# A change to a kernel

A Trainium2 kernel in raw Bass. Each change is traced through the code before it is run; then its result is given, and at the end why.

## The inputs

From the reference program:

~~~python
kernel_name = 'mk_perceiver_d1_seqx_r2_772d72'
~~~

The reference program's inputs, by name, type and shape:

~~~text
x: float32 [16, 64, 1024]
ctx_512: float32 [16, 1601, 256]
L0_xattn_Wq: float32 [1024, 1024]
L0_xattn_Wkv_expand: float32 [2048, 256]
L0_xattn_Wout: float32 [1024, 1024]
L0_attn_Wq: float32 [1024, 1024]
L0_attn_bq: float32 [1024]
L0_attn_Wk: float32 [1024, 1024]
L0_attn_bk: float32 [1024]
L0_attn_Wv: float32 [1024, 1024]
L0_attn_bv: float32 [1024]
L0_attn_Wo: float32 [1024, 1024]
L0_attn_bo: float32 [1024]
L0_ffn_W0: float32 [4096, 1024]
L0_ffn_bias0: float32 [4096]
L0_ffn_W1: float32 [1024, 4096]
L0_ffn_bias1: float32 [1024]
~~~

## The kernel

This version passes the check below. Parts that the changes do not touch are left out, as marked.

~~~python
from contextlib import ExitStack
import numpy as np
import concourse.bass as bass
from concourse import mybir
F32 = mybir.dt.float32
F32R = mybir.dt.float32r
F16 = mybir.dt.float16
ALU = mybir.AluOpType
ACT = mybir.ActivationFunctionType
AX = mybir.AxisListType
P = 128
BATCHES, SEQ, HIDDEN = 16, 64, 1024
CTX = 256
FFN = 4096
HEAD_DIM = 64
LN_EPS = 1e-5
MASKED = -3.0e38
KB = HIDDEN // P
CKB = CTX // P
PAIRS = HIDDEN // (2 * HEAD_DIM)
TOKENS = BATCHES * SEQ // 2
TT = TOKENS // P
HB = BATCHES // 2
FB = FFN // P
FKB = FB // KB
SLOTS = 4
STAGES = [("cross", 0), ("cross", 1), ("self", 0), ("self", 1), ("ffn", 0), ("ffn", 1)]
ATTN_STAGES = 4
# ... lines 29 to 35 stand in the diff
def pair_product(i, p, which):
    return products_before(i) + 3 * p + which
def o_product(i, j):
    return products_before(i) + 3 * PAIRS + j
# ... lines 40 to 53 stand in the diff
    n = 0
    for k in range(i):
        kind = STAGES[k][0]
        if kind == "cross":
            n += 2 + (PAIRS if s < 2 else 0)
        elif kind == "self":
# ... lines 60 to 63 left out
def o_slot_use(i, j):
    kind = STAGES[i][0]
# ... lines 66 to 68 left out
def build(nc, x, ctxT, xWq, xWkv, xWo, sWq, sWk, sWv, sWo, fW, bq, bk, bv, bo, b0, b1, out):
    with ExitStack() as stack:
        def sb(name, shape, dt):
            return stack.enter_context(nc.sbuf_tensor(name, shape, dt))
        def psum(name, cols=512):
            return stack.enter_context(nc.psum_tensor(name, [P, cols], F32))
        def sem(name):
            return stack.enter_context(nc.semaphore(name))
        res = sb("res", [P, 2, TT, HIDDEN], F32)
        xn_hi = sb("xn_hi", [P, 2, KB, TOKENS], F32R)
        low = sb("low", [P, 4, KB, TOKENS], F32R)
        xn_lo = [low[:, 0], low[:, 3]]
# ... lines 81 to 91 left out
        v_hi = sb("v_hi", [P, TT, P], F32R)
        v_lo = sb("v_lo", [P, TT, P], F32R)
        probs = sb("probs", [P, HB, SEQ], F32)
        pd_hi = sb("pd_hi", [P, TT, 2, 2, SEQ], F32R)
# ... lines 96 to 101 stand in the diff
        ident16 = sb("ident16", [P, P], F16)
        mask = sb("mask", [P, SEQ], F32)
        bq_sb, bk_sb, bv_sb, bo_sb, b1_sb = (sb(n, [P, KB], F32) for n in ("bq_sb", "bk_sb", "bv_sb", "bo_sb", "b1_sb"))
        b0_sb = sb("b0_sb", [P, FB], F32)
        stats = sb("stats", [P, TT, 2, 6], F32)
        mv = sb("mv", [P, TT, 2], F32)
        var_eps = sb("var_eps", [P, TT], F32)
        rstd = sb("rstd", [P, TT], F32)
        minus_half = sb("minus_half", [P, TT], F32)
# ... lines 111 to 114 left out
        bank_t = [psum("bank_t0"), psum("bank_t1")]
        bank_s = psum("bank_s")
        bank_av = psum("bank_av", 2 * TOKENS)
        x_landed = [sem(f"x_landed{n}") for n in range(2 * TT)]
        ctx_landed, bias_landed = sem("ctx_landed"), sem("bias_landed")
        landed = [sem(f"landed{s}") for s in range(SLOTS)]
        hi_done = [sem(f"hi_done{s}") for s in range(SLOTS)]
        ready = [sem(f"ready{s}") for s in range(SLOTS)]
        ctx_hi_done, ctx_ready = sem("ctx_hi_done"), sem("ctx_ready")
# ... lines 124 to 131 stand in the diff
        at_hi_done = sem("at_hi_done")
# ... lines 133 to 138 stand in the diff
        pd_cleared = sem("pd_cleared")
        stored = sem("stored")
        START = 1
        def wait(eng, s, value):
            if not (isinstance(value, int) and value <= 0):
                eng.wait_ge(s, value)
        def pair_tiles(i):
            return [(0, 0), (1, 2)] if STAGES[i][0] == "cross" else [(0, 0), (1, 1), (2, 2)]
        def pair_source(i, p, s):
            if STAGES[i][0] == "cross":
                return (xWq, xWkv)[s][bass.ds(p, 1)]
# ... lines 150 to 157 stand in the diff
            slots = {w: s for s, w in pair_tiles(i)}
            if which not in slots:
                return None
            s = slots[which]
            if isinstance(p, int) and p == PAIRS - 1:
                j = next(j for j in range(4) if o_slot(kind, j) == s)
                return o_tile(i, j)
            return s, slot_uses_before(i, s) + p + 1, pair_source(i, p + 1, s), tile_cols(i, s)
        def o_tile(i, j):
            kind = STAGES[i][0]
# ... lines 168 to 170 left out
        def first_tile(i, s):
            if i == len(STAGES):
                return None
            if STAGES[i][0] == "ffn":
                return s, slot_uses_before(i, s), fW[s:s + 1], KB
            if s in [t[0] for t in pair_tiles(i)]:
                return s, slot_uses_before(i, s), pair_source(i, 0, s), tile_cols(i, s)
            return None
# ... lines 179 to 182 left out
        def after_ffn(i, j):
            if isinstance(j, int) and j >= FFN_TILES - 4:
                return first_tile(i + 1, j % 4)
            s = j[1] if isinstance(j, tuple) else j % 4
            at = j[0] if isinstance(j, tuple) else j
            use = slot_uses_before(i, s) + (j[2] if isinstance(j, tuple) else j // 4) + 1
            return s, use, fW[bass.ds(at + 4, 1)], KB
        @block.sync
        def _(sp):
            def load(tile):
                if tile is None:
                    return
                s, use, src, blocks = tile
                sp.wait_ge(ready[s], use + START)
# ... lines 197 to 207 stand in the diff
            for i in range(ATTN_STAGES):
                for p in [0]:
                    for w in range(3):
                        load(after_pair(i, 0, w))
                    for tile in early_o_tiles(i):
                        load(tile)
                with sp.Fori(1, PAIRS - 1) as p:
# ... lines 215 to 223 left out
            for i in range(ATTN_STAGES, len(STAGES)):
                half = STAGES[i][1]
                def store(o, r):
                    sp.wait_ge(res_done, (i - ATTN_STAGES) * KB + r + 1)
                    for t in range(TT):
                        sp.dma_start(out[half, t, :, bass.ds(o * P, P)],
                                     res[:, half, t, bass.ds(o * P, P)]).then_inc(stored, 16)
# ... lines 231 to 239 left out
                for s in range(SLOTS):
                    load(after_ffn(i, FFN_TILES - 4 + s))
                for o in range(KB - 2, KB):
                    store(o, o)
            sp.wait_ge(stored, 16 * 2 * KB * TT)
        @block.scalar
# ... lines 246 to 252 stand in the diff
                s, use, _, blocks = tile
                act.wait_ge(landed[s], 16 * (use + 1))
                wait(act, products, freed)
                nc.scalar.activation(w_hi[:, s, 0:blocks, :], raw[:, s, 0:blocks, :], ACT.Copy).then_inc(hi_done[s], 1)
            def round_ctx(n):
                act.wait_ge(ctx_landed, 16 * (n + 1))
                nc.scalar.activation(ctx_hi[:], ctx_raw[:], ACT.Copy).then_inc(ctx_hi_done, 1)
# ... lines 260 to 263 left out
            def take_pair(i, p, *between):
# ... lines 265 to 270 left out
                wait(act, s_full, PAIRS * i + p)
# ... lines 272 to 276 left out
                if not isinstance(p, int) or p > 0:
                    act.wait_ge(t_full[0], pair_t_uses(i, p))
                evacuate(vT[:], pj[2][:], bv_sb[:, col] if self_attn else None).then_inc(pj_taken[2], 1)
                round_tile(after_pair(i, p, 2), pair_product(i, p, 2) + 1)
            def exp_pair(i, p):
                scale = HEAD_DIM ** -0.5 if STAGES[i][0] == "cross" else 1.0 / 4.0
                act.wait_ge(s_taken, PAIRS * i + p + 1 + START)
                nc.scalar.activation(probs[:], probs[:], ACT.Exp, scale=scale).then_inc(exp_done, 1)
            def values_hi(i, p):
                wait(act, av_full, PAIRS * i + p)
                act.wait_ge(t_full[0], pair_t_uses(i, p) + 1)
                nc.scalar.activation(v_hi[:].rearrange("p t d -> p (t d)"), bank_t[0][:], ACT.Copy).then_inc(v_hi_done, 1)
            def probs_hi(i, p):
                act.wait_ge(t_full[1], pair_t_uses(i, p) + 1)
                for b in range(2):
                    rows = slice(SEQ * b, SEQ * (b + 1))
                    nc.scalar.activation(pd_hi[rows, :, :, b, :], bank_t[1][rows].rearrange("p (t h q) -> p t h q", t=TT, h=2),
                                         ACT.Copy).then_inc(pd_hi_done, 1)
            def attn_hi(i, p):
                act.wait_ge(av_full, PAIRS * i + p + 1)
                for h in range(2):
                    head = slice(HEAD_DIM * h, HEAD_DIM * (h + 1))
# ... lines 299 to 333 stand in the diff
                probs_hi(i, PAIRS - 1)
                attn_hi(i, PAIRS - 1)
                for j in range(KB):
                    b = O_BANKS[j]
                    act.wait_ge(products, o_product(i, j) + 1)
                    act.wait_ge(t_full[j % 2], o_t_uses(i, j))
                    evacuate(o_T[j % 2][:], pj[b][:], bo_sb[:, j:j + 1] if STAGES[i][0] == "self" else None).then_inc(pj_taken[b], 1)
# ... lines 341 to 343 left out
            for i in range(ATTN_STAGES, len(STAGES)):
                before = products_before(i)
                gelus = (i - ATTN_STAGES) * FB
                def gelu(j, s):
                    act.wait_ge(products, before + j + 1)
                    wait(act, hidden_done, gelus + j - 1)
                    nc.scalar.activation(gel[:, s % 2, :], pj[s % 2][:], ACT.Gelu, bias=b0_sb[:, bass.ds(j, 1)]).then_inc(gel_done, 1)
                def first_group():
                    for s in range(SLOTS):
                        gelu(s, s)
# ... lines 354 to 361 stand in the diff
                def take_out(o, b, tiles):
                    for s in range(SLOTS):
                        act.wait_ge(products, o * 4 + (before + FB + s + 1))
                        if s == SLOTS - 1:
                            act.wait_ge(t_full[b], ffn_t_uses(i, 0) + o_half(o, b))
                            nc.scalar.activation(e_T[:, b, :], pj[b][:], ACT.Identity, bias=b1_sb[:, bass.ds(o, 1)]).then_inc(e_done, 1)
                        round_tile(tiles[s], o * 4 + (before + FB + s + 1))
# ... lines 369 to 377 left out
        def lower(engine, eng, tile):
            if tile is None:
                return
            s, use, _, blocks = tile
            eng.wait_ge(hi_done[s], use + 1)
            engine.tensor_tensor(w_lo[:, s, 0:blocks, :], raw[:, s, 0:blocks, :], w_hi[:, s, 0:blocks, :].bitcast(F32),
                                 ALU.subtract).then_inc(ready[s], 1)
        @block.gpsimd
        def _(pool):
            nc.gpsimd.memset(minus_half[:], -0.5).then_inc(const_set, 1)
            nc.gpsimd.memset(ident[:], 0.0).then_inc(const_set, 1)
            nc.gpsimd.memset(mask[:], 0.0).then_inc(const_set, 1)
            pool.wait_ge(const_set, 3)
            nc.gpsimd.affine_select(out=ident[:], in_=ident[:], compare_op=ALU.not_equal, fill=1.0, base=0,
                                    pattern=[[-1, P]], channel_multiplier=1).then_inc(const_set, 1)
            pool.wait_ge(const_set, 4)
            nc.gpsimd.tensor_copy(ident16[:], ident[:]).then_inc(const_done, 1)
            def lower_ctx(n):
# ... lines 396 to 406 stand in the diff
                nc.gpsimd.affine_select(out=mask[part], in_=mask[part], compare_op=ALU.is_ge, fill=MASKED, base=0,
                                        pattern=[[-1, SEQ]], channel_multiplier=1).then_inc(const_done, 1)
# ... lines 409 to 419 stand in the diff
                with pool.Fori(1, PAIRS - 1) as p:
                    for w in range(3):
                        lower(nc.gpsimd, pool, after_pair(i, p, w))
                for w in range(3):
                    lower(nc.gpsimd, pool, after_pair(i, PAIRS - 1, w))
                for j in range(KB):
# ... lines 426 to 480 stand in the diff
                self_attn = STAGES[i][0] == "self"
                n = PAIRS * i + p
                t_uses = pair_t_uses(i, p)
                scores = bank_s[:].rearrange("p (b k) -> p b k", b=HB)
                dve.wait_ge(s_full, n + 1)
                dve.wait_ge(t_full[1], t_uses)
                if not self_attn:
                    if isinstance(n, int) and n == 0:
                        dve.wait_ge(const_done, 3)
                    nc.vector.tensor_tensor(probs[:], scores, mask[:].unsqueeze(1).to_broadcast([P, HB, SEQ]),
                                            ALU.add).then_inc(soft_step, 1)
                    dve.wait_ge(soft_step, soft_steps(i, p, 1))
                    scores = probs[:]
                k = 0 if self_attn else 1
                nc.vector.tensor_reduce(row_max[:], scores, AX.X, ALU.max).then_inc(soft_step, 1)
                dve.wait_ge(soft_step, soft_steps(i, p, k + 1))
                nc.vector.tensor_tensor(probs[:], scores, by_batch(row_max[:]), ALU.subtract).then_inc(s_taken, 1)
# ... lines 498 to 505 left out
            def values_lo(i, p):
                dve.wait_ge(v_hi_done, PAIRS * i + p + 1)
                nc.vector.tensor_tensor(v_lo[:].rearrange("p t d -> p (t d)"), bank_t[0][:],
                                        v_hi[:].rearrange("p t d -> p (t d)").bitcast(F32), ALU.subtract).then_inc(t_taken[0], 1)
            def probs_lo(i, p):
                for b in range(2):
                    rows = slice(SEQ * b, SEQ * (b + 1))
                    dve.wait_ge(pd_hi_done, (PAIRS * i + p) * 2 + (b + 1))
                    last = nc.vector.tensor_tensor(pd_lo[rows, :, :, b, :],
                                                   bank_t[1][rows].rearrange("p (t h q) -> p t h q", t=TT, h=2),
                                                   pd_hi[rows, :, :, b, :].bitcast(F32), ALU.subtract)
                last.then_inc(t_taken[1], 1)
            def attn_lo(i, p):
                at = bass.ds(p, 1)
                for h in range(2):
                    head = slice(HEAD_DIM * h, HEAD_DIM * (h + 1))
                    dve.wait_ge(at_hi_done, (PAIRS * i + p) * 2 + (h + 1))
                    last = nc.vector.tensor_tensor(at_lo[head, at, :].rearrange("p a (t q) -> p (a t) q", t=TT),
                                                   bank_av[head].rearrange("p (t h q) -> p t h q", t=TT, h=2)[:, :, h, :],
                                                   at_hi[head, at, :].rearrange("p a (t q) -> p (a t) q", t=TT).bitcast(F32),
                                                   ALU.subtract)
                last.then_inc(av_taken, 1)
            def soft_steps(i, p, k):
# ... lines 529 to 544 stand in the diff
                    dve.wait_ge(t_full[g], o_t_uses(i, j) + 1)
                    here = res[:, half, :, j * P:(j + 1) * P]
                    nc.vector.tensor_tensor(here, here, bank_t[g][:].rearrange("p (t f) -> p t f", t=TT),
                                            ALU.add).then_inc(t_taken[g], 1)
                for g in range(2):
                    dve.wait_ge(t_taken[g], o_t_uses(i, KB - 1) + 1)
            for i in range(ATTN_STAGES, len(STAGES)):
                half = STAGES[i][1]
                gelus = (i - ATTN_STAGES) * FB
# ... lines 554 to 564 stand in the diff
                        lower(nc.vector, dve, after_ffn(i, (g * 4 + s, s, g)))
                def add_out(o, b, half_o):
                    dve.wait_ge(t_full[b], half_o + (ffn_t_uses(i, 0) + 1))
                    here = res[:, half, :, bass.ds(o * P, P)]
                    nc.vector.tensor_tensor(here, here, bank_t[b][:, 0:256].bitcast(F16).rearrange("p (t f) -> p t f", t=TT),
                                            ALU.add).then_inc(res_done, 1)
                def out_step(o, tiles, add):
# ... lines 572 to 586 left out
        def _(pe):
# ... lines 588 to 590 left out
            def accumulate(bank, terms, start=True, stop=True):
                for n, (lhs, rhs) in enumerate(terms):
                    last = nc.tensor.matmul(bank[:], lhs, rhs, start=start and n == 0, stop=stop and n == len(terms) - 1)
# ... lines 594 to 601 left out
            def project(i, p, which, *between):
                kind, half = STAGES[i]
                pe.wait_ge(pj_taken[which], bank_uses_before(i, which) + p + START)
                s = which if kind == "self" else min(which, 1)
                if which == 0 or kind == "self" or which == 1:
                    tile_ready(s, slot_uses_before(i, s) + p)
                if kind == "cross" and which:
                    blocks, hi, lo = range(CKB * (which - 1), CKB * which), ctx_hi, ctx_lo
                else:
                    blocks, hi, lo = range(KB), xn_hi[:, half], xn_lo[half]
                cuts = [0, *(block for block, _ in between), len(blocks)]
                for n, (first, end) in enumerate(zip(cuts, cuts[1:])):
                    if n:
                        between[n - 1][1]()
                    if first < end:
                        terms = list(exact(s, blocks[first:end], hi[:, first:end], lo[:, first:end]))
                        last = accumulate(pj[which], terms, start=first == 0, stop=end == len(blocks))
                last.then_inc(products, 1)
            def scores_inputs(i, p):
                n = PAIRS * i + p
                pe.wait_ge(pj_taken[0], bank_uses_before(i, 0) + p + 1 + START)
                pe.wait_ge(pj_taken[1], bank_uses_before(i, 1) + p + 1 + START)
                pe.wait_ge(s_taken, n + START)
            def scores():
                for b in range(HB):
                    cols = slice(SEQ * b, SEQ * (b + 1))
                    for h in range(2):
# ... lines 629 to 635 stand in the diff
                    cols = slice(t * P, (t + 1) * P)
                    last = nc.tensor.transpose(bank_t[0][:, cols], vT[:, cols], ident[:])
                last.then_inc(t_full[0], 1)
            def transpose_probs(i, p):
                pe.wait_ge(probs_ready, PAIRS * i + p + 1)
                pe.wait_ge(t_taken[1], pair_t_uses(i, p))
                flat = probs[:].rearrange("p b k -> p (b k)")
                for t in range(TT):
                    cols = slice(t * P, (t + 1) * P)
                    last = nc.tensor.transpose(bank_t[1][:, cols], flat[:, cols], ident[:])
                last.then_inc(t_full[1], 1)
            def weigh_values(i, p):
                if isinstance(i, int) and i == 0 and isinstance(p, int):
                    pe.wait_ge(pd_cleared, 2)
                pe.wait_ge(t_taken[0], pair_t_uses(i, p) + 1)
                pe.wait_ge(t_taken[1], pair_t_uses(i, p) + 1)
                pe.wait_ge(av_taken, PAIRS * i + p + START)
                for t in range(TT):
                    terms = [(v[:, t, :], pd[:, t].rearrange("p h b q -> p (h b q)"))
# ... lines 655 to 699 stand in the diff
                    s, b = o_slot(kind, j), O_BANKS[j]
                    if start:
                        pe.wait_ge(pj_taken[b], bank_uses_before(i, b) + PAIRS + j // 3 + START)
                        tile_ready(s, o_slot_use(i, j))
                    terms = list(exact(s, blocks, at_hi[:, blocks.start:blocks.stop], at_lo[:, blocks.start:blocks.stop]))
                    return accumulate(pj[b], terms, start, stop)
                def open_tiles(*parts):
                    for j, first, end in parts:
# ... lines 708 to 713 stand in the diff
                transpose_probs(i, last)
                pe.wait_ge(av_taken, PAIRS * i + last + START)
                open_tiles((1, 2, 7), (0, 6, 7))
                weigh_values(i, last)
                open_tiles((2, 0, 7))
                pe.wait_ge(av_taken, PAIRS * i + last + 1 + START)
                def transpose_o(j):
                    g, b = j % 2, O_BANKS[j]
                    pe.wait_ge(pj_taken[b], bank_uses_before(i, b) + PAIRS + j // 3 + 1 + START)
                    pe.wait_ge(t_taken[g], o_t_uses(i, j))
                    for t in range(TT):
                        cols = slice(t * P, (t + 1) * P)
                        done = nc.tensor.transpose(bank_t[g][:, cols], o_T[g][:, cols], ident[:])
                    done.then_inc(t_full[g], 1)
                for j in range(KB):
                    if j < 3:
                        o_part(j, range(KB - 1, KB), False, True).then_inc(products, 1)
                    else:
# ... lines 732 to 744 stand in the diff
                            pe.wait_ge(gel_done, g * 4 + (n * FB + s - 1))
                        elif isinstance(g, int):
                            if n == 0:
                                pe.wait_ge(pj_taken[b], bank_base + START)
                            else:
                                pe.wait_ge(e_done, n * KB)
                        else:
                            pe.wait_ge(gel_done, g * 4 + (n * FB + s - 1))
# ... lines 753 to 758 stand in the diff
                        pe.wait_ge(hidden_done, (n + 1) * FB)
                    else:
                        pe.wait_ge(e_done, o + (n * KB - 1))
                    for s in range(SLOTS):
                        tile_ready(s, o + (slot_uses_before(i, s) + FB // 4))
                        terms = [(w[:, s, k, :], hidden[:, s * KB + k, :]) for k in range(KB) for w in (w_hi, w_lo)]
                        accumulate(pj[b], terms, start=s == 0, stop=s == SLOTS - 1).then_inc(products, 1)
                        if s == 0 and before is not None:
                            transpose_e(before, 1 - b)
# ... lines 768 to 774 stand in the diff
                    for t in range(TT):
# ... lines 776 to 785 stand in the diff
                with pe.Fori(1, KB // 2) as g:
                    ffn_down(g * 2, 0, g * 2 - 1)
                    ffn_down(g * 2 + 1, 1, g * 2)
# ... lines 789 to 823 left out
~~~

## The check

Each version is built for the chip and then run in the instruction-level simulator with its race detector on. The run must end, and the outputs must be finite and agree with the reference within bounds. A version can fail by a data race, a semaphore race, a deadlock, NaN or inf, wrong values, a read of memory that it has not written, or a refusal by the build. The simulator fills memory that was never written with NaN and refuses most reads of bytes that still belong to an earlier tile. The race detector takes semaphore waits and drains, with what follows from them, as order. Queue order serves between TensorE's matmuls and transposes, except in the row-tile case below; on another engine it does not order a compute instruction's write after an earlier compute instruction's read, whatever the distance. It also counts as data races, when nothing orders them, two engines on one PSUM bank and 32-partition quadrant, reads included; two matmuls from different row tiles of one tiling mode into one bank and quadrant; and two Pool instructions in which different Q7 cores both read or both write the same 16 partitions, the cores being counted from each operand's start partition. A wait on an engine's compute instruction covers its earlier compute instructions. Most reads of SBUF or PSUM bytes last written under another tensor's name are refused, padding included.

## Change 1, to the kernel above

~~~diff
--- before.py
+++ after.py
@@ -29,7 +29,7 @@
 O_BANKS = [j % 3 for j in range(KB)]
 O_PER_BANK = [O_BANKS.count(b) for b in range(3)]
 PRODUCTS = 3 * PAIRS + KB
-T_USES = 4 + PAIRS + KB // 2
+T_USES = PAIRS + KB // 2
 FFN_TILES = FB + KB * FKB
 def products_before(i):
     return PRODUCTS * min(i, ATTN_STAGES) + FFN_TILES * max(i - ATTN_STAGES, 0)
@@ -40,14 +40,16 @@
 def bank_uses_before(i, b):
     attn = min(i, ATTN_STAGES) * (PAIRS + O_PER_BANK[b])
     return attn + (max(i - ATTN_STAGES, 0) * (FB + KB) // 2 if b < 2 else 0)
-def ln_uses(i):
-    return T_USES * i + 4 if i >= 0 else 0
 def pair_t_uses(i, p):
-    return ln_uses(i) + 4 + p
+    return T_USES * i + p
 def o_t_uses(i, j):
-    return ln_uses(i) + 4 + PAIRS + j // 2
+    return T_USES * i + PAIRS + j // 2
 def ffn_t_uses(i, o):
-    return ln_uses(ATTN_STAGES) + 4 + (i - ATTN_STAGES) * KB // 2 + o // 2
+    return T_USES * ATTN_STAGES + (i - ATTN_STAGES) * KB // 2 + o // 2
+def ln_tiles(n, t):
+    return TT * n + t
+def xn_by_vector(n, t):
+    return t // 2 if n == 0 else TT // 2 + TT * (n - 1) + t
 def o_slot(kind, j):
     return ((2, 3, 0, 1) if kind == "cross" else (3, 0, 1, 2))[j % 4]
 def slot_uses_before(i, s):
@@ -96,6 +98,7 @@
         pd_lo = sb("pd_lo", [P, TT, 2, 2, SEQ], F32R)
         o_T = [kT, vT]
         xn = sb("xn", [P, 2, HIDDEN], F32)
+        ffn_tiles = xn[:].rearrange("p a f -> p (a f)").bitcast(F16).rearrange("p (t f) -> p t f", t=TT)
         gel = sb("gel", [P, 2, TOKENS], F16)
         e_T = sb("e_T", [P, 2, TOKENS], F16)
         ident = sb("ident", [P, P], F32)
@@ -124,8 +127,10 @@
         products = sem("products")
         pj_taken = [sem(f"pj_taken{b}") for b in range(3)]
         t_full = [sem("t_full0"), sem("t_full1")]
-        t_hi = [sem("t_hi0"), sem("t_hi1")]
         t_taken = [sem("t_taken0"), sem("t_taken1")]
+        ln_full = [sem("ln_full0"), sem("ln_full1")]
+        ln_hi = [sem("ln_hi0"), sem("ln_hi1")]
+        ln_taken = [sem("ln_taken0"), sem("ln_taken1")]
         s_full, s_taken = sem("s_full"), sem("s_taken")
         av_full, av_taken = sem("av_full"), sem("av_taken")
         v_hi_done, pd_hi_done = sem("v_hi_done"), sem("pd_hi_done")
@@ -133,6 +138,7 @@
         exp_done, probs_ready = sem("exp_done"), sem("probs_ready")
         soft_step, ln_step = sem("soft_step"), sem("ln_step")
         var_done, rstd_done, xn_done = sem("var_done"), sem("rstd_done"), sem("xn_done")
+        xn_by_pool_done = sem("xn_by_pool_done")
         gel_done, hidden_done = sem("gel_done"), sem("hidden_done")
         e_done, res_done = sem("e_done"), sem("res_done")
         const_set, const_done = sem("const_set"), sem("const_done")
@@ -150,8 +156,6 @@
             return (sWq, sWk, sWv)[s][bass.ds(p, 1)]
         def tile_cols(i, s, in_pairs=True):
             return 2 * CKB if in_pairs and STAGES[i][0] == "cross" and s == 1 else KB
-        def refills(i):
-            pass
         block = stack.enter_context(nc.Block())
         def after_pair(i, p, which):
             kind = STAGES[i][0]
@@ -197,11 +201,10 @@
                 sp.dma_start(raw[:, s, 0:blocks, :], src.rearrange("a p k f -> (a p) k f")).then_inc(landed[s], 16)
             def load_x(n):
                 sp.dma_start(res[:, n // TT, n % TT, :], x[n]).then_inc(x_landed[n], 16)
-            load_x(0)
+            for n in range(TT):
+                load_x(n)
             load(first_tile(0, 0))
             sp.dma_start(ctx_raw[:], ctxT[0]).then_inc(ctx_landed, 16)
-            for n in range(1, TT):
-                load_x(n)
             load(first_tile(0, 1))
             for n in range(TT, 2 * TT):
                 load_x(n)
@@ -246,7 +249,6 @@
         def _(act):
             for n, (dst, src) in enumerate([(bq_sb, bq), (bk_sb, bk), (bv_sb, bv), (bo_sb, bo), (b1_sb, b1), (b0_sb, b0)]):
                 act.dma_start(dst[:], src).then_inc(bias_landed, 16)
-            act.wait_ge(bias_landed, 16 * 6)
             def round_tile(tile, freed):
                 if tile is None:
                     return
@@ -299,35 +301,41 @@
                     nc.scalar.activation(at_hi[head, bass.ds(p, 1), :].rearrange("p a (t q) -> p (a t) q", t=TT),
                                          bank_av[head].rearrange("p (t h q) -> p t h q", t=TT, h=2)[:, :, h, :],
                                          ACT.Copy).then_inc(at_hi_done, 1)
-            def normalised(i):
-                half = STAGES[i + 1][1]
-                ffn = STAGES[i + 1][0] == "ffn"
-                for t in range(TT):
-                    for g in range(2):
-                        act.wait_ge(t_full[g], ln_uses(i if i >= 0 else -1) + t + 1)
-                        dst = xn_hi[:, half, 4 * g:4 * g + 4, t * P:(t + 1) * P]
-                        src = bank_t[g][:, 0:256].bitcast(F16) if ffn else bank_t[g][:]
-                        nc.scalar.activation(dst, src.rearrange("p (k t) -> p k t", k=4), ACT.Copy)\
-                            .then_inc(t_taken[g] if ffn else t_hi[g], 1)
+            def normalised(n, t):
+                kind, half = STAGES[n]
+                ffn = kind == "ffn"
+                for g in range(2):
+                    act.wait_ge(ln_full[g], ln_tiles(n, t) + 1)
+                    dst = xn_hi[:, half, 4 * g:4 * g + 4, bass.ds(t * P, P)]
+                    src = bank_t[g][:, 0:256].bitcast(F16) if ffn else bank_t[g][:]
+                    nc.scalar.activation(dst, src.rearrange("p (k t) -> p k t", k=4), ACT.Copy)\
+                        .then_inc(ln_taken[g] if ffn else ln_hi[g], 1)
+            normalised(0, 0)
             round_tile(first_tile(0, 0), 0)
+            normalised(0, 1)
             round_ctx(0)
-            normalised(-1)
+            normalised(0, 2)
+            normalised(0, 3)
             round_tile(first_tile(0, 1), 0)
             for i in range(ATTN_STAGES):
+                if STAGES[i][0] == "self":
+                    act.wait_ge(bias_landed, 16 * 6)
                 take_pair(i, 0)
-                normalised(i)
                 for tile in early_o_tiles(i):
                     round_tile(tile, products_before(i))
-                def attend_and_take(i, p, out_before):
+                def pair_step(p, out_before=True, norm=False):
+                    if norm:
+                        normalised(i + 1, p - 2)
                     if out_before:
                         attn_hi(i, p - 2)
                     values_hi(i, p - 1)
                     exp_pair(i, p - 1)
                     take_pair(i, p, lambda: probs_hi(i, p - 1))
-                attend_and_take(i, 1, False)
-                with act.Fori(2, PAIRS - 1) as p:
-                    attend_and_take(i, p, True)
-                attend_and_take(i, PAIRS - 1, True)
+                pair_step(1, out_before=False)
+                with act.Fori(2, 2 + TT) as p:
+                    pair_step(p, norm=True)
+                for p in range(2 + TT, PAIRS):
+                    pair_step(p)
                 attn_hi(i, PAIRS - 2)
                 values_hi(i, PAIRS - 1)
                 exp_pair(i, PAIRS - 1)
@@ -354,8 +362,11 @@
                         round_tile(after_ffn(i, s), before + s + 1)
                 first_group()
                 if i == ATTN_STAGES:
-                    normalised(i)
-                with act.Fori(1, FB // 4) as g:
+                    for s in range(SLOTS):
+                        gelu(SLOTS + s, s)
+                        normalised(i + 1, s)
+                        round_tile(after_ffn(i, SLOTS + s), before + SLOTS + s + 1)
+                with act.Fori(2 if i == ATTN_STAGES else 1, FB // 4) as g:
                     for s in range(SLOTS):
                         gelu(g * 4 + s, s)
                         round_tile(after_ffn(i, (g * 4 + s, s, g)), g * 4 + (before + s + 1))
@@ -396,11 +407,20 @@
                 pool.wait_ge(ctx_hi_done, n + 1)
                 nc.gpsimd.tensor_tensor(ctx_lo[:], ctx_raw[:], ctx_hi[:].bitcast(F32), ALU.subtract).then_inc(ctx_ready, 1)
             def inverse_root(n):
-                pool.wait_ge(var_done, n + 1)
+                pool.wait_ge(var_done, TT + n)
                 nc.gpsimd.tensor_tensor(rstd[:], var_eps[:], minus_half[:], ALU.pow).then_inc(rstd_done, 1)
+            for t in range(TT):
+                pool.wait_ge(var_done, t + 1)
+                nc.gpsimd.tensor_tensor(rstd[:, t:t + 1], var_eps[:, t:t + 1], minus_half[:, t:t + 1], ALU.pow).then_inc(rstd_done, 1)
+                if t % 2 == 0:
+                    pool.wait_ge(rstd_done, t + 1)
+                    wait(pool, ln_full[1], t - 1)
+                    nc.gpsimd.tensor_scalar(xn[:, 0, :], res[:, 0, t, :], mv[:, t, 0:1], rstd[:, t:t + 1],
+                                            ALU.subtract, ALU.mult).then_inc(xn_by_pool_done, 1)
             lower(nc.gpsimd, pool, first_tile(0, 0))
-            inverse_root(0)
-            pool.wait_ge(rstd_done, 1)
+            lower_ctx(0)
+            lower(nc.gpsimd, pool, first_tile(0, 1))
+            pool.wait_ge(ready[1], 1 + START)
             for h in range(2):
                 part = slice(SEQ * h, SEQ * (h + 1))
                 pool.wait_ge(const_done, 1 + h)
@@ -409,11 +429,10 @@
             pool.wait_ge(const_done, 3)
             nc.gpsimd.memset(pd_hi[:].bitcast(F32), 0.0).then_inc(pd_cleared, 1)
             nc.gpsimd.memset(pd_lo[:].bitcast(F32), 0.0).then_inc(pd_cleared, 1)
-            lower_ctx(0)
-            lower(nc.gpsimd, pool, first_tile(0, 1))
             for i in range(ATTN_STAGES):
+                lower(nc.gpsimd, pool, after_pair(i, 0, 0))
                 inverse_root(i + 1)
-                for w in range(3):
+                for w in range(1, 3):
                     lower(nc.gpsimd, pool, after_pair(i, 0, w))
                 for tile in early_o_tiles(i):
                     lower(nc.gpsimd, pool, tile)
@@ -426,55 +445,45 @@
                     if i == 0 and j == 0:
                         lower_ctx(1)
                     lower(nc.gpsimd, pool, after_o(i, j))
+            lower(nc.gpsimd, pool, after_ffn(ATTN_STAGES, 0))
             inverse_root(ATTN_STAGES + 1)
+            for s in range(1, SLOTS):
+                lower(nc.gpsimd, pool, after_ffn(ATTN_STAGES, s))
         @block.vector
         def _(dve):
             ln_steps = 0
-            def statistics(n, half):
+            def ordered(instruction):
                 nonlocal ln_steps
-                for t in range(TT):
+                instruction.then_inc(ln_step, 1)
+                ln_steps += 1
+                dve.wait_ge(ln_step, ln_steps)
+            def statistics(n, tiles):
+                half = STAGES[n][1]
+                for t in tiles:
                     if n < 2:
                         dve.wait_ge(x_landed[half * TT + t], 16)
                     for g in range(2):
                         last = nc.vector.bn_stats(stats[:, t, g, :], res[:, half, t, g * 512:(g + 1) * 512])
-                last.then_inc(ln_step, 1)
-                ln_steps += 1
-                dve.wait_ge(ln_step, ln_steps)
-                for t in range(TT):
+                ordered(last)
+                for t in tiles:
                     last = nc.vector.bn_aggr(mv[:, t, :], stats[:, t, :, :].rearrange("p g s -> p (g s)"))
-                last.then_inc(ln_step, 1)
-                ln_steps += 1
-                dve.wait_ge(ln_step, ln_steps)
-                nc.vector.tensor_scalar(var_eps[:], mv[:, :, 1], LN_EPS, None, ALU.add).then_inc(var_done, 1)
-            def normalise(i):
-                kind, half = STAGES[i + 1]
-                ffn = kind == "ffn"
-                n = i + 1
-                uses = ln_uses(i)
-                statistics(n, half)
-                dve.wait_ge(rstd_done, n + 1)
-                def one(t):
-                    dst = xn[:, t % 2, 0:HIDDEN // 2].bitcast(F16) if ffn else xn[:, t % 2, :]
-                    wait(dve, t_full[1], uses + t - 1 if t >= 2 else (uses if i >= 0 else 0))
-                    nc.vector.tensor_scalar(dst, res[:, half, t, :], mv[:, t, 0:1], rstd[:, t:t + 1],
-                                            ALU.subtract, ALU.mult).then_inc(xn_done, 1)
-                def rest(t):
-                    if ffn:
-                        return
-                    for g in range(2):
-                        hi_count = hi_uses(i, t)
-                        dve.wait_ge(t_hi[g], hi_count)
-                        cols = (slice(None), slice(4 * g, 4 * g + 4), slice(t * P, (t + 1) * P))
-                        nc.vector.tensor_tensor(xn_lo[half][cols], bank_t[g][:].rearrange("p (k t) -> p k t", k=4),
-                                                xn_hi[:, half][cols].bitcast(F32), ALU.subtract).then_inc(t_taken[g], 1)
-                one(0)
-                one(1)
-                for t in range(TT):
-                    rest(t)
-                    if t + 2 < TT:
-                        one(t + 2)
-            def hi_uses(i, t):
-                return TT * (i + 1) + t + 1
+                ordered(last)
+                cols = slice(tiles[0], tiles[-1] + 1)
+                nc.vector.tensor_scalar(var_eps[:, cols], mv[:, cols, 1], LN_EPS, None, ALU.add).then_inc(var_done, 1)
+            def scale_tile(n, t, buffer):
+                dve.wait_ge(rstd_done, t + 1 if n == 0 else TT + n)
+                here = bass.ds(t, 1)
+                nc.vector.tensor_scalar(buffer, res[:, STAGES[n][1], here, :].rearrange("p a f -> p (a f)"),
+                                        mv[:, here, 0], rstd[:, here], ALU.subtract, ALU.mult).then_inc(xn_done, 1)
+            def norm_lo(n, t):
+                kind, half = STAGES[n]
+                if kind == "ffn":
+                    return
+                for g in range(2):
+                    dve.wait_ge(ln_hi[g], ln_tiles(n, t) + 1)
+                    cols = (slice(None), slice(4 * g, 4 * g + 4), bass.ds(t * P, P))
+                    nc.vector.tensor_tensor(xn_lo[half][cols], bank_t[g][:].rearrange("p (k t) -> p k t", k=4),
+                                            xn_hi[:, half][cols].bitcast(F32), ALU.subtract).then_inc(ln_taken[g], 1)
             def by_batch(ap):
                 return ap.unsqueeze(2).to_broadcast([P, HB, SEQ])
             def softmax(i, p, *between):
@@ -529,16 +538,35 @@
                 per = {"cross": 4, "self": 3}
                 before = sum(per[STAGES[n][0]] * PAIRS for n in range(i))
                 return p * per[STAGES[i][0]] + (before + k)
-            normalise(-1)
+            statistics(0, [0])
+            statistics(0, [1])
+            statistics(0, [2])
+            scale_tile(0, 1, xn[:, 1, :])
+            statistics(0, [3])
+            norm_lo(0, 0)
+            dve.wait_ge(ln_full[1], 2)
+            scale_tile(0, 3, xn[:, 1, :])
+            for t in range(1, TT):
+                norm_lo(0, t)
             for i in range(ATTN_STAGES):
                 half = STAGES[i][1]
-                normalise(i)
-                softmax(i, 0, lambda: values_lo(i, 0))
-                probs_lo(i, 0)
-                with dve.Fori(1, PAIRS) as p:
+                statistics(i + 1, range(TT))
+                one_tile = xn[:, 0, 0:HIDDEN // 2].bitcast(F16) if STAGES[i + 1][0] == "ffn" else xn[:, 0, :]
+                def attend(p, scale_next, norm=False):
+                    if norm:
+                        norm_lo(i + 1, p - 1)
                     softmax(i, p, lambda: values_lo(i, p))
-                    attn_lo(i, p - 1)
+                    if not isinstance(p, int) or p > 0:
+                        attn_lo(i, p - 1)
+                    if scale_next:
+                        scale_tile(i + 1, p, one_tile)
                     probs_lo(i, p)
+                attend(0, True)
+                with dve.Fori(1, TT) as p:
+                    attend(p, True, norm=True)
+                attend(TT, False, norm=True)
+                with dve.Fori(TT + 1, PAIRS) as p:
+                    attend(p, False)
                 attn_lo(i, PAIRS - 1)
                 for j in range(KB):
                     g = j % 2
@@ -554,11 +582,14 @@
                 def copy_hidden(j, s):
                     dve.wait_ge(gel_done, gelus + j + 1)
                     nc.vector.tensor_copy(hidden[:, bass.ds(j, 1), :].rearrange("p a t -> p (a t)"), gel[:, s % 2, :]).then_inc(hidden_done, 1)
+                if i == ATTN_STAGES:
+                    statistics(i + 1, range(TT))
+                    for t in range(TT):
+                        scale_tile(i + 1, t, ffn_tiles[:, t, :])
                 for s in range(SLOTS):
                     copy_hidden(s, s)
-                    lower(nc.vector, dve, after_ffn(i, s))
-                if i == ATTN_STAGES:
-                    normalise(i)
+                    if i > ATTN_STAGES:
+                        lower(nc.vector, dve, after_ffn(i, s))
                 with dve.Fori(1, FB // 4) as g:
                     for s in range(SLOTS):
                         copy_hidden(g * 4 + s, s)
@@ -629,7 +660,10 @@
                         head = slice(HEAD_DIM * h, HEAD_DIM * (h + 1))
                         last = nc.tensor.matmul(bank_s[head, cols], qT[head, cols], kT[head, cols], start=True, stop=True)
                 last.then_inc(s_full, 1)
-            def transpose_v(i, p):
+            def transpose_v(i, p, normed=False):
+                if normed:
+                    for g in range(2):
+                        pe.wait_ge(ln_taken[g], ln_tiles(i + 1, p))
                 pe.wait_ge(pj_taken[2], bank_uses_before(i, 2) + p + 1 + START)
                 pe.wait_ge(t_taken[0], pair_t_uses(i, p))
                 for t in range(TT):
@@ -655,45 +689,55 @@
                              for v, pd in ((v_hi, pd_hi), (v_hi, pd_lo), (v_lo, pd_hi))]
                     last = accumulate(bank_av[:, t * 2 * P:(t + 1) * 2 * P], terms)
                 last.then_inc(av_full, 1)
-            def normalised(i):
-                ffn = STAGES[i + 1][0] == "ffn"
-                for t in range(TT):
-                    pe.wait_ge(xn_done, TT * (i + 1) + t + 1)
-                    for g in range(2):
-                        wait(pe, t_taken[g], ln_uses(i) + t)
-                        for k in range(4):
-                            cols = slice((4 * g + k) * P, (4 * g + k + 1) * P)
-                            if ffn:
-                                last = nc.tensor.transpose(bank_t[g][:, 0:256].bitcast(F16)[:, k * P:(k + 1) * P],
-                                                           xn[:, t % 2, 0:HIDDEN // 2].bitcast(F16)[:, cols], ident16[:])
-                            else:
-                                last = nc.tensor.transpose(bank_t[g][:, k * P:(k + 1) * P], xn[:, t % 2, cols], ident[:])
-                        last.then_inc(t_full[g], 1)
+            def normalised(n, t, tile):
+                ffn = STAGES[n][0] == "ffn"
+                if n == 0 and t % 2 == 0:
+                    pe.wait_ge(xn_by_pool_done, t // 2 + 1)
+                else:
+                    pe.wait_ge(xn_done, xn_by_vector(n, t) + 1)
+                for g in range(2):
+                    for k in range(4):
+                        cols = slice((4 * g + k) * P, (4 * g + k + 1) * P)
+                        dst = bank_t[g][:, 0:256].bitcast(F16) if ffn else bank_t[g]
+                        if k == 0:
+                            wait(pe, ln_taken[g], ln_tiles(n, t))
+                            if 0 < n <= ATTN_STAGES:
+                                pe.wait_ge(t_taken[g], pair_t_uses(n - 1, t) + 1)
+                            elif n:
+                                pe.wait_ge(t_taken[g], ffn_t_uses(ATTN_STAGES, 0))
+                        last = nc.tensor.transpose(dst[:, k * P:(k + 1) * P], tile[:, cols], (ident16 if ffn else ident)[:])
+                    last.then_inc(ln_full[g], 1)
             def xn_is_ready(i):
                 for g in range(2):
-                    pe.wait_ge(t_taken[g], ln_uses(i - 1) + 4)
-            normalised(-1)
+                    pe.wait_ge(ln_taken[g], ln_tiles(i + 1, 0))
+            for t in range(TT):
+                normalised(0, t, xn[:, t % 2, :])
+            finish = None
             for i in range(ATTN_STAGES):
                 kind, half = STAGES[i]
                 xn_is_ready(i)
+                project(i, 0, 0, *([(2, finish)] if finish else []))
                 if kind == "cross":
-                    project(i, 0, 0)
                     pe.wait_ge(ctx_ready, i + 1)
-                    project(i, 0, 1)
-                    project(i, 0, 2)
-                else:
-                    for which in range(3):
-                        project(i, 0, which)
-                normalised(i)
+                project(i, 0, 1)
+                project(i, 0, 2)
+                one_tile = xn[:, 0, 0:HIDDEN // 2].bitcast(F16) if STAGES[i + 1][0] == "ffn" else xn[:, 0, :]
                 probs_at = 0 if kind == "cross" else KB // 2
-                def pair_step(p):
+                def pair_step(p, values_before=True, norm=False):
+                    if norm:
+                        normalised(i + 1, p - 2, one_tile)
+                    def attend():
+                        scores()
+                        if values_before:
+                            weigh_values(i, p - 2)
                     scores_inputs(i, p - 1)
-                    project(i, p, 0, (1, scores), (2, lambda: transpose_v(i, p - 1)))
+                    project(i, p, 0, (1, attend), (2, lambda: transpose_v(i, p - 1, norm)))
                     project(i, p, 1, (probs_at, lambda: transpose_probs(i, p - 1)))
                     project(i, p, 2)
-                    weigh_values(i, p - 1)
-                pair_step(1)
-                with pe.Fori(2, PAIRS) as p:
+                pair_step(1, values_before=False)
+                with pe.Fori(2, 2 + TT) as p:
+                    pair_step(p, norm=True)
+                with pe.Fori(2 + TT, PAIRS) as p:
                     pair_step(p)
                 last = PAIRS - 1
                 def o_part(j, blocks, start, stop):
@@ -708,6 +752,7 @@
                         o_part(j, range(first, end), first == 0, False)
                 scores_inputs(i, last)
                 scores()
+                weigh_values(i, last - 1)
                 transpose_v(i, last)
                 pe.wait_ge(av_taken, PAIRS * i + last - 1 + START)
                 open_tiles((0, 0, 6), (1, 0, 2))
@@ -732,13 +777,14 @@
                         o_part(j, range(0, KB), True, True).then_inc(products, 1)
                     if j:
                         transpose_o(j - 1)
-                transpose_o(KB - 1)
+                def finish(transpose_o=transpose_o):
+                    transpose_o(KB - 1)
             for i in range(ATTN_STAGES, len(STAGES)):
                 half = STAGES[i][1]
                 n = i - ATTN_STAGES
                 bank_base = bank_uses_before(i, 0)
-                xn_is_ready(i if i == ATTN_STAGES else ATTN_STAGES + 1)
-                def ffn_up(g):
+                xn_is_ready(i)
+                def ffn_up(g, after=None):
                     for s in range(SLOTS):
                         b = s % 2
                         if s >= 2:
@@ -753,6 +799,8 @@
                         tile_ready(s, slot_uses_before(i, s) + g)
                         terms = [(w[:, s, k, :], xn_hi[:, half, k, :]) for k in range(KB) for w in (w_hi, w_lo)]
                         accumulate(pj[b], terms).then_inc(products, 1)
+                        if after:
+                            after(s)
                 def ffn_down(o, b, before=None):
                     if isinstance(o, int) and o < 2:
                         pe.wait_ge(gel_done, (n + 1) * FB)
@@ -768,7 +816,7 @@
                 def transpose_e(o, b):
                     pe.wait_ge(e_done, o + (n * KB + 1))
                     if isinstance(o, int) and n * KB + o < 2:
-                        pe.wait_ge(t_taken[b], ffn_t_uses(i, o))
+                        pe.wait_ge(ln_taken[b], ln_tiles(i + 2, 0))
                     else:
                         pe.wait_ge(res_done, o + (n * KB - 1))
                     bank16 = bank_t[b][:, 0:256].bitcast(F16)
@@ -776,10 +824,12 @@
                         cols = slice(t * P, (t + 1) * P)
                         done = nc.tensor.transpose(bank16[:, cols], e_T[:, b, cols], ident16[:])
                     done.then_inc(t_full[b], 1)
-                ffn_up(0)
                 if i == ATTN_STAGES:
-                    normalised(i)
-                with pe.Fori(1, FB // 4) as g:
+                    ffn_up(0, lambda s: s == 0 and finish())
+                    ffn_up(1, lambda s: normalised(i + 1, s, ffn_tiles[:, s, :]))
+                else:
+                    ffn_up(0)
+                with pe.Fori(2 if i == ATTN_STAGES else 1, FB // 4) as g:
                     ffn_up(g)
                 ffn_down(0, 0)
                 ffn_down(1, 1, 0)
~~~

### Trace

1. Hunks in order.
 - Index helpers: `T_USES` 16 to 12; `ln_uses` removed; `ln_tiles` and `xn_by_vector` added.
 - `ffn_tiles` is a view of `xn` as [P, 4, 1024] fp16.
 - Semaphores: `t_hi` becomes `ln_full`, `ln_hi`, `ln_taken`; `xn_by_pool_done` is added.
 - SP loads four x tiles first.
 - ACT: the bias wait moves to self stages; `normalised(n, t)` is spread over pairs 2..5 and FFN group 1.
 - Pool: per-tile `rstd` for stage 0, Pool writes of `xn[:, 0]`, `pd` memsets moved later, FFN lowers taken from DVE.
 - DVE: `statistics`, `scale_tile`, `norm_lo`, `attend`.
 - PE: `normalised(n, t, tile)`, values delayed one pair, last `transpose_o` put off as `finish` into the next stage.

2. Opening, `xn` buffers. Pool writes `xn[:, 0, :]` for t=0 and t=2; for t=2 `wait(pool, ln_full[1], t - 1)` is >=1, so PE has finished tile 0 in both banks. DVE writes `xn[:, 1, :]` for t=1, then `dve.wait_ge(ln_full[1], 2)` before t=3. PE waits `xn_by_pool_done` 1, 2 and `xn_done` 1, 2 (`xn_by_vector(0,1)=0`, `(0,3)=1`). The counts match.

3. Opening, `rstd` and `mv`. Pool waits `var_done` t+1 and then its own `rstd_done` t+1 before using the column. DVE rewrites `mv` in `statistics(1, ...)`. Could that run over Pool's read at t=2? `norm_lo(0, 2)` waits `ln_hi` 3, which follows ACT, PE and `xn_by_pool_done` 2. Ordered. For the rewrite of `rstd`, `inverse_root(1)` waits `var_done >= 5`; DVE issues that after four single increments and `scale_tile(0, 3)`, and Pool's own read is covered by `pool.wait_ge(ready[1], 1 + START)`.

4. Opening, progress. DVE runs statistics 0..2 and scale 1, needing `rstd_done` 2, which needs only `var_done` 2. PE tile 1 needs `ln_taken` 1 from `norm_lo(0, 0)`, issued before DVE's `ln_full[1] >= 2` wait. ACT takes tiles 0..3 with rounding between them that needs only landed data. This part advances.

5. Pool Q7 partitions. The mask selects starting at partition 64 follow full-width instructions; `ready[1] >= 2` is met only after `lower(first_tile(0, 1))` if START counts as the initial unit (those lines are left out), and it covers earlier Pool work. The `const_done` waits 1, 2, 3 separate the selects and memsets.

6. Is the `pd` clear still ordered? `weigh_values` waits `pd_cleared` only for an integer p, and now p=0 arrives as `p - 2` inside `Fori(2, 2 + TT)`, so that line is not emitted there. However, after the memsets Pool runs `lower(after_pair(0, 0, 0))`, the second use of slot 0, and PE's `project(0, 1, 0)` calls `tile_ready(0, ...)` for it. `transpose_probs(0, 0)` comes after on PE, its `t_full[1]` gates ACT's `probs_hi`, and the first `weigh_values` is later still on PE. A wait on a compute instruction covers its engine's earlier compute instructions, so the chain orders memset, write and read.

7. Shared transpose banks in stage 0. `normalised(1, 0)` in pair_step(2) waits `ln_taken >= 4` and `t_taken[g] >= pair_t_uses(0, 0) + 1 = 1`. `transpose_v(0, 1, True)` then waits `ln_taken >= ln_tiles(1, 1) = 5`. `norm_lo(1, 0)` raises it to 5 at the start of DVE's `attend(1)`, before softmax 1. ACT does `normalised(1, 0)` first in its pair_step(2). At the last norm trip, p=5, tile 3 is taken with `ln_tiles(1, 4) = 8`, reached by `attend(TT, False, norm=True)`. No cycle appears. `one_tile` is rewritten only after `norm_lo` has seen `ln_hi` on both banks.

8. Bias: cross stages evacuate with None, and the wait stands before the first self stage. Nothing reads a bias earlier in the printed lines.

9. The deferred transpose. The lines are:
 `def transpose_o(j):` with `pe.wait_ge(pj_taken[b], bank_uses_before(i, b) + PAIRS + j // 3 + 1 + START)` and `pe.wait_ge(t_taken[g], o_t_uses(i, j))`, then `def finish(transpose_o=transpose_o): transpose_o(KB - 1)`.
 The default argument pins the function. Does it pin `i`? `transpose_o` takes only `j`; `i` is the variable of `for i in range(ATTN_STAGES)` in the enclosing PE function, read when the function is called. The call formerly stood in the same iteration. Now it is made from `project(i, 0, 0, *([(2, finish)] if finish else []))` in the next one; `project`'s own parameter `i` does not reach the closure.

10. Numbers for the first call, made while i=1 and meant for stage 0. j=7, g=1, b=`O_BANKS[7]`=1. The intended wait is `bank_uses_before(0, 1)` 0 + 8 + 2 + 1 + 1 = 12. The emitted one is `bank_uses_before(1, 1)` = 8+3 = 11, plus 12, giving 23. `t_taken[1]` is likewise asked for `o_t_uses(1, 7)` = 12+8+3 = 23 in place of 11.

11. Can `pj_taken[1]` reach 23? At this point stage 0 has given START + 8 pair uses + 3 output uses = 12. The other 11 come from ACT evacuating bank 1 in stage 1, each after a PE product of stage 1. PE is stopped inside `project(1, 0, 0)`, ahead of `last.then_inc(products, 1)` and of every stage-1 write to `pj[1]`. ACT waits in `take_pair(1, 0)`; DVE waits `t_full[1]` for j=7 of stage 0, which only this `finish` would raise. The wait can never be met.

12. Does anything rescue it? An `i` rebound in the left-out lines would have to stand inside `transpose_o`, whose body is printed whole. The later `finish` calls, up to i=4 in the FFN loop, carry the same shift.

13. Remaining FFN places, briefly. `ffn_tiles` gives each of the four tiles its own bytes; `xn_by_vector(5, t)` = 2+16+t matches 2+4*4 earlier `xn_done` increments. Pool takes over the four lowers that DVE drops for i=4. These come after the stop in any case.

14. Forecast: stage 0 looks well ordered, its riskiest access, the moved `pd` clear, being closed by the `tile_ready` chain. The late-bound `i` in `transpose_o` is certain on every schedule: PE should stop at the first projection of stage 1 waiting for 23 where 12 is the most reachable, with ACT and DVE waiting on PE. A deadlock is expected.

Verdict before the run: it deadlocks (chance of passing: 4 in 100).

### Result

The version deadlocked.

~~~text
DeadlockException: Deadlock detected!
simulate(): machine quiescent with 11 timeline(s) still parked — deadlock:
  Core 0: PE waits for ACT, ACT waits for PE.
  The program has branches, so an instruction said to be still to come may never run.
  Core 0: PE is stuck at I-4643 (EventSemaphore, just before kernel.py:771): pj_taken1 (Sem126) is 12 and must be >= 23. ACT I-860 (Activation, kernel.py:264) would add 1, but comes 3 instructions after I-855, where ACT is stuck; 23 more instructions would add to it.
  Core 0: ACT is stuck at I-855 (EventSemaphore, just before kernel.py:258): products (Sem124) is 32 and must be >= 33. PE I-4665 (Matmult, kernel.py:624) would add 1, but comes 22 instructions after I-4643, where PE is stuck; 111 more instructions would add to it.
  Core 0: DVE is stuck at I-2692 (TensorTensor, kernel.py:575): t_full1 (Sem129) is 11 and must be >= 12. PE I-4647 (Matmult, kernel.py:771) would add 1, but comes 4 instructions after I-4643, where PE is stuck; 28 more instructions would add to it.
  Core 0: 
~~~

## Trying a fix

Steps 9 to 11 hold: `pj_taken1` is 12 against 23, and `t_full1` is 11, because `finish` reads stage 1's `i`. `transpose_o` must bind its own `i`. Separately, `ffn_up(1, ...)` passes an integer, so `elif isinstance(g, int):` drops the `gel_done` waits of its first two products; only group 0 belongs there.

~~~diff
--- before.py
+++ after.py
@@ -763,5 +763,5 @@
                 open_tiles((2, 0, 7))
                 pe.wait_ge(av_taken, PAIRS * i + last + 1 + START)
-                def transpose_o(j):
+                def transpose_o(j, i=i):
                     g, b = j % 2, O_BANKS[j]
                     pe.wait_ge(pj_taken[b], bank_uses_before(i, b) + PAIRS + j // 3 + 1 + START)
@@ -790,5 +790,5 @@
                         if s >= 2:
                             pe.wait_ge(gel_done, g * 4 + (n * FB + s - 1))
-                        elif isinstance(g, int):
+                        elif isinstance(g, int) and g == 0:
                             if n == 0:
                                 pe.wait_ge(pj_taken[b], bank_base + START)
~~~

Binding `i` makes the first deferred wait 12 on `pj_taken[1]` and 11 on `t_taken[1]`, both already reachable. Group 1's first two products then wait for `gel_done` 3 and 4, so gelu 2 and 3 have read `pj[0]` and `pj[1]`. Those gelus need only group 0 products and copies, so no cycle is added. The remaining risk is a fault in the later stages that the first deadlock hid; a pass is likely. Chance of passing: 82 in 100.

The patched version passed the check.

The run confirms that the build completes without deadlock or reported race and with values in bounds; the patched version was not run on a chip. The patch cures both faults and keeps `finish` deferred. The `gel_done` hunk was not tested alone, so its need rests on the code; it gives up an unsafe overlap of group 1's first two products with ACT's reads. A default `i=i` on `finish` alone would not do: the body of `transpose_o` would still read the outer `i`.

## Why change 1 failed

A nested Python function reads an enclosing loop variable when it is called. Before the change `transpose_o(KB - 1)` ran in its own iteration, so `i` was still the right stage. The other rule concerns reuse of a bank: the integer branch of `ffn_up` serves only a first use. Before the change group 1 came from `pe.Fori(1, FB // 4)`, so `g` was no integer and the `gel_done` wait was emitted. A chip would hang too: the emitted wait is unsatisfiable, which the Trainium skill's page on debugging hangs lists as a cause.

The trace in hindsight. The forecast was right. Steps 9 to 11 decided it, and they hold.

Step 5 rested partly on left-out lines about START. Steps 2 to 8 conclude that the opening and stage 0 advance; the run's arrival at stage 1 supports that they do not block, and the patched version passed with those parts unchanged. Step 13's FFN counts were first run in the patched version. The trace named no second fault, and step 13 passed over one: with the integer `g` of 1, `ffn_up(1, ...)` takes the first-use branch, `pe.wait_ge(pj_taken[b], bank_base + START)`, for s below 2. PE does not wait there on `gel_done` for ACT's last read of `pj[b]` before overwriting it. The failing run stopped before that point, and the patched version mended it in the same try, so no run shows that fault by itself.

To carry over. When a call to a nested function is deferred past its loop iteration, check each loop variable the body reads and recompute its waits with the value held at the call; a default argument that saves the function does not save its variables. When a loop trip is peeled into an integer call, check each branch that tests for an integer.
